# A change to a kernel

A Trainium2 kernel in raw Bass. Each change is traced through the code before it is run; then its result is given, and at the end why.

## The inputs

From the reference program:

~~~python
kernel_name = 'mk_early_fusion_d1_tok_img1024_r4_550f61'
~~~

The reference program's inputs, by name, type and shape:

~~~text
x: float32 [16, 3, 256, 256]
txt: float32 [16, 128, 256]
L0_tok_scharr: float32 [2, 1, 3, 3]
L0_attn_qkv_w: float32 [768, 256]
L0_attn_qkv_b: float32 [768]
L0_attn_proj_w: float32 [256, 256]
L0_attn_proj_b: float32 [256]
L0_ffn_gate_w: float32 [8, 256]
L0_ffn_gate_b: float32 [8]
L0_ffn_w1: float32 [8, 256, 352]
L0_ffn_b1: float32 [8, 352]
L0_ffn_w3: float32 [8, 256, 352]
L0_ffn_b3: float32 [8, 352]
L0_ffn_w2: float32 [8, 352, 256]
L0_ffn_b2: float32 [8, 256]
L0_ffn_sw1: float32 [256, 352]
L0_ffn_sb1: float32 [352]
L0_ffn_sw3: float32 [256, 352]
L0_ffn_sb3: float32 [352]
L0_ffn_sw2: float32 [352, 256]
L0_ffn_sb2: float32 [256]
~~~

## The kernel

This version passes the check below. Parts that the changes do not touch are left out, as marked.

~~~python
from contextlib import ExitStack
import concourse.bass as bass
from concourse import mybir
F32 = mybir.dt.float32
F16 = mybir.dt.float16
U32 = mybir.dt.uint32
I32 = mybir.dt.int32
ALU = mybir.AluOpType
ACT = mybir.ActivationFunctionType
AX = mybir.AxisListType.X
P = 128
IMG = 256
C = 256
KC = C // P
HEADS, HD = 16, 16
QUADS, G = 4, 4
WINDOW = 64
SCALE = HD ** -0.5
# ... lines 19 to 30 left out
BLK = 8
# ... lines 32 to 37 left out
def need(eng, sem, value):
    if not (isinstance(value, int) and value <= 0):
        eng.wait_ge(sem, value)
def program(nc, x, txt, scharr, qkv_w, qkv_b, proj_w, proj_b, gate_w, gate_b, w1, b1, w3, b3, w2, b2,
            sw1, sb1, sw3, sb3, sw2, sb2, k_ident, k_sel, k_own_dx, k_mask_a, k_mask_t, k_aug_k, k_turn_c,
            k_parity, k_before, k_tri, k_ebase, k_tile, out):
# ... lines 44 to 47 left out
    N = T * P
# ... lines 49 to 56 left out
    with ExitStack() as ctx:
# ... lines 58 to 60 left out
        before = sb("before", [P, E, E])
# ... lines 62 to 79 left out
        tile_i = sb("tile_i", [P, E], I32)
        tile_f = sb("tile_f", [P, E])
        back = sb("back", [P, E])
        tile_cum = sb("tile_cum", [1, E])
        tile_red = sb("tile_red", [1, 4, NT])
        tile_tab = sb("tile_tab", [1, 2, NT], I32)
        w1_h = sb("w1_h", [P, EA, KC, HID], F16)
        w1_l = sb("w1_l", [P, EA, KC, HID], F16)
        w3_h = sb("w3_h", [P, EA, KC, HID], F16)
        w3_l = sb("w3_l", [P, EA, KC, HID], F16)
        w2_h = sb("w2_h", [P, EA, HC, C], F16)
        w2_l = sb("w2_l", [P, EA, HC, C], F16)
        with ExitStack() as pa:
            def sa(name, shape, dt=F32):
                return pa.enter_context(nc.sbuf_tensor(name, shape, dt))
            stage = sa("stage", [P, 2 * NW + HC * C])
            nat = stage[:, 0:8 * C].rearrange("p (j c) -> p j c", c=C)
# ... lines 97 to 103 stand in the diff
            taps = sa("taps", [P, 6])
            conv_h = sa("conv_h", [P, 2, 32], F16)
            conv_l = sa("conv_l", [P, 2, 32], F16)
            strip = sa("strip", [P, 2, BLK, IMG], F16)
            bq4 = sa("bq4", [P, 6])
            bv = sa("bv", [P, C])
            pb = sa("pb", [P, C])
            gb = sa("gb", [P, E])
            qkvT_h = sa("qkvT_h", [P, KC, 3 * C], F16)
            qkvT_l = sa("qkvT_l", [P, KC, 3 * C], F16)
            projT_h = sa("projT_h", [P, KC, C], F16)
            projT_l = sa("projT_l", [P, KC, C], F16)
            gateT_h = sa("gateT_h", [P, KC, E], F16)
            gateT_l = sa("gateT_l", [P, KC, E], F16)
            xin = sa("xin", [P, 2, 3, IMG])
            gray = xin[:, :, 0]
            gray_hl = sa("gray_hl", [P, 2, 2, IMG + 2], F16)
# ... lines 121 to 131 left out
            q_n = sa("q_n", [P, 2, N], F16)
            q_h = sa("q_h", [P, 2, 2, N], F16)
            q_l = sa("q_l", [P, 2, N], F16)
            k_h = sa("k_h", [P, 2, N], F16)
            k_l = sa("k_l", [P, 2, N], F16)
            v_pad = sa("v_pad", [P, T, HEADS, 2 * HD])
# ... lines 138 to 142 left out
            mx = sa("mx", [P, 2, T, P], F16)
            k_a = sa("k_a", [P, QUADS, N], F16)
            aug_r = sa("aug_r", [P, N], F16)
            prob = sa("prob", [P, 2, G, N])
# ... lines 147 to 181 left out
            moved = se("moved", [P, E, B * T, 2])
            b2b = se("b2b", [P, E, C])
            xg = se("xg", [P, 2, 2, C])
            xe_h = se("xe_h", [P, 2, KC, TW], F16)
            xe_l = se("xe_l", [P, 2, KC, TW], F16)
            yo = se("yo", [P, 2, 2, C])
            x2c = se("x2c", [P, 2, 2, KC, N], F16)
            h1c = se("h1c", [P, 2, T, C])
            yg = se("yg", [P, 2, T, 2, C])
            idxc = se("idxc", [P, 2, T, 2], U32)
            acc = se("acc", [P, 2, T, C])
            u3 = se("u3", [P, 2, N])
            prd = se("prd", [P, 2, N])
            hs = se("hs", [P, 2, N])
            hT_h = se("hT_h", [P, 2, HC, N], F16)
            hT_l = se("hT_l", [P, 2, HC, N], F16)
        s = {n: ctx.enter_context(nc.semaphore(n)) for n in (
# ... lines 199 to 205 stand in the diff
            "total", "padidx", "padsc", "tab", "tabc",
            "xg0", "xg1", "xT3", "xeh", "xel", "up", "u3", "prod", "silu", "hl", "yps", "yo", "st0", "st1",
            "cx0", "cx1", "ch0", "ch1", "idxc", "g0", "g1", "cup", "cu3", "cprod", "csilu", "chl", "cyps", "gated", "bgated",
            "cacc", "cfirst", "cdone", "co0", "co1")}
        N_CONST, N_CONST2 = 5, 8
        def mm3(out_ap, lh, ll, rh, rl, start, stop):
            nc.tensor.matmul(out_ap, lh, rh, start=start, stop=False)
            nc.tensor.matmul(out_ap, lh, rl, start=False, stop=False)
            return nc.tensor.matmul(out_ap, ll, rh, start=False, stop=stop)
        def row(v):
            return v.rearrange("(a n) -> a n", a=1)
        def rows_of(c):
            return P if c < HC - 1 else HLAST
        def bank_tiles(k):
            return ps[:, FB + k, :].rearrange("p (t d) -> p t d", t=2) if k == 0 else ps[:, FB + 1:FB + 2, 0:C]
        def own_half(v):
            return bass.AP(tensor=v.tensor, offset=v.offset, ap=[v.ap[0], v.ap[1], [4 * HD, HEADS // 2], [3 * HD, 2], [1, HD]])
# ... lines 223 to 246 left out
        def _(sp):
# ... lines 248 to 259 left out
            def strips(n):
                sp.wait_ge(s["gray_st"], 64 + 32 * n + 32)
                for a in range(2):
                    for dx in range(3):
                        line = gray_d[a, 0:DXR, dx:dx + IMG]
                        src = bass.AP(tensor=line.tensor, offset=line.offset, ap=[line.ap[0], [32 * (IMG + 2), BLK], [1, IMG]])
                        sp.dma_start(strip[DXR * dx:DXR * (dx + 1), a], src).then_inc(s["strip"], 16)
            load_x(0)
            sp.dma_start(filt[:, :, :].rearrange("p j n -> p (j n)"), scharr.rearrange("a b c d -> b (a c d)").to_broadcast([P, 18])).then_inc(s["consts_f"], 16)
            for dst, src in ((sel, k_sel), (own_dx, k_own_dx)):
                sp.dma_start(dst[:], src).then_inc(s["consts_f"], 16)
            sp.wait_ge(s["gray_z"], 1)
            for a in range(2):
                sp.dma_start(gray_d[a, 0:1, :], gray_hl[0:1, a, 0, :]).then_inc(s["gray_st"], 16)
                sp.dma_start(gray_d[a, IMG + 1:IMG + 4, :], gray_hl[0:3, a, 0, :]).then_inc(s["gray_st"], 16)
            sp.dma_start(nat[:, 0:6, :], qkv_w.rearrange("(j p) c -> p j c", p=P)).then_inc(s["nat_in"], 16)
            sp.dma_start(ident[:], k_ident).then_inc(s["nat_in"], 16)
            sp.dma_start(nat[:, 6:8, :], proj_w.rearrange("(j p) c -> p j c", p=P)).then_inc(s["nat_in"], 16)
            sp.dma_start(gate_n[:, :], gate_w).then_inc(s["nat_in"], 16)
            sp.dma_start(rows_qb[:, :], qkv_b.rearrange("(j p) -> j p", p=P)).then_inc(s["nat_in"], 16)
            sp.wait_ge(s["pads"], 2)
            for dst, be, bs in ((rows_b1, b1, sb1), (rows_b3, b3, sb3)):
                f = dst[:, :, :].rearrange("e c p -> e (c p)")
                sp.dma_start(f[0:E, 0:HID], be).then_inc(s["rb_in"], 16)
                sp.dma_start(f[E:EA, 0:HID], row(bs)).then_inc(s["rb_in"], 16)
            gray_out(0)
            load_x(1)
            load_txt(0)
# ... lines 288 to 294 stand in the diff
            for dst, src in ((before, k_before), (tri, k_tri), (ebase, k_ebase), (tile_no, k_tile)):
                sp.dma_start(dst[:], src).then_inc(s["consts2"], 16)
            sp.wait_ge(s["strip"], 96)
            gray_out(1)
            sp.wait_ge(s["conv"], 2)
            strips(1)
            def store(n):
                need(sp, s["h1s"], n + 1)
                sp.dma_start(h1_d[n], h1[:, :, :]).then_inc(s["h1_out"], 16)
                need(sp, s["x2l"], n + 1)
                sp.dma_start(x2_d[n], x2[:, :, :, :]).then_inc(s["x2_out"], 16)
            def swap(n, ch):
                sp.wait_ge(s["sum"], 4 * n + 2 * ch + 2)
                need(sp, s["lnd"], 2 * n + ch)
                need(sp, s["aof"], 2 * n + ch)
                for g in range(G):
                    lo, hi = slice(32 * g, 32 * g + HD), slice(32 * g + HD, 32 * g + 2 * HD)
# ... lines 312 to 322 stand in the diff
                    gray_out(i + 2)
# ... lines 324 to 331 stand in the diff
            def rows(dram, r):
                return dram[bass.ds(r, TW), :].rearrange("(t p) d -> p t d", p=P)
            sp.wait_ge(s["total"], 1)
            sp.wait_ge(s["scat"], 96 * B)
            sp.wait_ge(s["x2_out"], 16 * B)
            sp.wait_ge(s["h1_out"], 16 * B)
            sp.wait_ge(s["padidx"], 1)
            for e in range(E):
                behind = sp.value_load(pad_row[0:1, e:e + 1], min_val=0, max_val=E * REGION - TW)
                sp.dma_start(rows(xs_d, behind), zrow[:, :].rearrange("p (a c) -> p a c", a=1).to_broadcast([P, 2, C])).then_inc(s["padsc"], 16)
            sp.wait_ge(s["padsc"], 16 * E)
            sp.wait_ge(s["tab"], 1)
            def load_tile(j, par, used):
                need(sp, s["xT3"], used)
                first = sp.value_load(tile_tab[0:1, 1, bass.ds(j, 1)], min_val=0, max_val=E * REGION - TW)
                sp.dma_start(xg[:, par], rows(xs_d, first)).then_inc(s[f"xg{par}"], 16)
# ... lines 348 to 375 left out
        def _(pe):
# ... lines 377 to 403 left out
            def turn_rows(src, sem):
                for k in range(KC):
                    for t in range(T):
                        last = nc.tensor.transpose(ps[:, FB + k, t * P:(t + 1) * P], src[:, t, k * P:(k + 1) * P], ident[:, :])
                last.then_inc(sem, 1)
            def qk(n, c):
                for k in range(KC):
                    w = slice(c * P, (c + 1) * P)
                    last = mm3(ps[:, FB + (c < 2), 0:N], qkvT_h[:, k, w], qkvT_l[:, k, w], xT_h[:, k, :], xT_l[:, k, :],
                               k == 0, k == KC - 1)
                last.then_inc(s["qk"], 1)
            def by_rows(lh, ll, rh, rl, sem, tiles=range(T)):
                for t in tiles:
                    for k in range(KC):
                        r = slice(t * P, (t + 1) * P)
# ... lines 419 to 422 left out
            def smax(n, q):
                c, pr = q // 2, q % 2
                for at, g in enumerate(ORDER):
                    need(pe, s["exp"], 16 * n + 4 * q - 3 + at)
# ... lines 427 to 430 left out
                for t in range(T):
                    for f in range(2):
                        n0 = t * P + HALF * f
                        lo = max(0, n0 - WINDOW)
                        for g in ORDER:
                            r = slice(32 * g, 32 * g + 32)
                            last = nc.tensor.matmul(ps[HALF * f:HALF * (f + 1), g, (t + 1) * P - (n0 + HALF - lo):(t + 1) * P], q_h[r, pr, c, n0:n0 + HALF],
                                                    k_h[r, c, lo:n0 + HALF], start=False, stop=True, skip_group_check=True)
                last.then_inc(s["smax"], 1)
            def masks(heads):
                for g in heads:
                    nc.tensor.matmul(ps[:, g, 0:N], ident_h[:, :], mask_t[:, :].rearrange("p (a w) -> p a w", a=1).to_broadcast([P, T, P]),
                                     start=True, stop=False, skip_group_check=True)
            def masks_and_turn(n, q):
                pe.wait_ge(s["mx"], 8 * n + 2 * q + 1)
                masks((2, 3))
                pe.wait_ge(s["mx"], 8 * n + 2 * q + 2)
                masks((0, 1))
                for t in range(T):
                    last = nc.tensor.matmul(ps[:, t, N:512], mx[:, q % 2, t, :], ident_h[:, :], start=False, stop=True, skip_group_check=True)
                last.then_inc(s["mxT"], 1)
# ... lines 452 to 458 stand in the diff
                            m0 = j * P + HALF * f
                            w = min(P, N - m0)
                            km, qn = slice(m0, m0 + HALF), slice(m0, m0 + w)
                            for g in ORDER:
                                r = slice(32 * g, 32 * g + 32)
                                kk, qq = ((k_h[r, c, km], q_h[r, pr, c, qn]), (k_l[r, c, km], q_h[r, pr, c, qn]), (k_a[r, q, km], aug_r[r, qn]))[step]
                                last = nc.tensor.matmul(ps[HALF * f:HALF * (f + 1), g, j * P:j * P + w], kk, qq, start=False, stop=step == 2,
                                                        skip_group_check=True)
                last.then_inc(s["st"], 1)
            def attend(n, q):
                need(pe, s["sum"], 4 * n + q)
                pe.wait_ge(s["exp"], 16 * n + 4 * q + G)
                for j in range(T):
                    for f in range(2):
                        m0 = j * P + HALF * f
                        w = min(P, N - m0)
                        for g in range(G):
# ... lines 476 to 478 left out
                last.then_inc(s["av"], 1)
            def gate(n):
                for t in range(T):
                    for k in range(KC):
                        r = slice(t * P, (t + 1) * P)
# ... lines 484 to 495 left out
                last.then_inc(s["pos"], 1)
            def front_x(n):
                pe.wait_ge(s["xn1"], n + 1)
                turn_rows(xn1, s["xT"])
            def value(tiles):
                by_rows(xT_h, xT_l, qkvT_h[:, :, 2 * C:], qkvT_l[:, :, 2 * C:], s["vps"], tiles)
            def tail_logits(n):
                pe.wait_ge(s["x2l"], n + 1)
                gate(n)
            conv(0, 0)
            conv(0, 1)
            pe.wait_ge(s["edge"], 2)
            front_x(0)
            pe.wait_ge(s["xTl"], 1)
            qk(0, 2)
            qk(0, 0)
            pe.wait_ge(s["k_lo"], 1)
# ... lines 513 to 519 stand in the diff
                smax(i, 0)
                if back1:
                    attend(i - 1, 3)
                pe.wait_ge(s["k_lo"], 2 * i + 2)
                pe.wait_ge(s["q_lo"], 2 * i + 2)
                value(range(2))
                masks_and_turn(i, 0)
                value(range(2, T))
                scores(i, 0)
                pe.wait_ge(s["vaug"], 2 * i + 2)
                if back2:
                    position(i - 2)
                if not last:
                    conv(i + 1, 0)
                smax(i, 1)
                attend(i, 0)
                if back2:
                    pe.wait_ge(s["pp"], i - 1)
                if not last:
                    conv(i + 1, 1)
                masks_and_turn(i, 1)
                scores(i, 1)
                if not last:
                    pe.wait_ge(s["edge"], 2 * i + 4)
# ... lines 544 to 550 stand in the diff
                    pe.wait_ge(s["h1"], 2 * i)
                if not last:
                    front_x(i + 1)
                masks_and_turn(i, 2)
                scores(i, 2)
                if not last:
                    pe.wait_ge(s["xTl"], i + 2)
                    qk(i + 1, 2)
                    qk(i + 1, 0)
                smax(i, 3)
                attend(i, 2)
                if not last:
                    pe.wait_ge(s["k_lo"], 2 * i + 3)
                    pe.wait_ge(s["q_lo"], 2 * i + 3)
                if back1:
                    pe.wait_ge(s["xn2"], i)
                    turn_rows(xn2[:, 1 - par], s["xT2"])
                masks_and_turn(i, 3)
                scores(i, 3)
                if back1:
                    tail_logits(i - 1)
                if not last:
                    qk(i + 1, 3)
                if back1:
# ... lines 575 to 581 stand in the diff
            pe.wait_ge(s["pp"], B - 1)
            pe.wait_ge(s["aol"], 2 * B)
            by_rows(aoT_h, aoT_l, projT_h, projT_l, s["pj"])
            pe.wait_ge(s["h1"], 2 * B)
            pe.wait_ge(s["xn2"], B)
            turn_rows(xn2[:, (B - 1) % 2], s["xT2"])
            tail_logits(B - 1)
            pe.wait_ge(s["lgs"], B)
            position(B - 1)
            pe.wait_ge(s["pp"], B)
            nc.tensor.matmul(ps[:, 0, 0:E], tri[:, 1, :], counts[:, :], start=True, stop=True).then_inc(s["total"], 1)
            pe.wait_ge(s["tab"], 1)
            pe.wait_ge(s["w_lo"], 4 * EA)
            def turn_tile(n, par, nth):
                pe.wait_ge(s[f"xg{par}"], nth)
                need(pe, s["xel"], n - 1)
                for t in range(2):
# ... lines 599 to 611 left out
            def down(n, par, t, e, names):
                for c in range(HC):
                    m = rows_of(c)
                    r = slice(t * P, (t + 1) * P)
# ... lines 616 to 663 left out
        def _(act):
# ... lines 665 to 674 left out
            for j in range(8):
                for k in range(KC):
                    at = j * KC + k
                    dst = qkvT_h[:, k, j * P:(j + 1) * P] if j < 6 else projT_h[:, k, (j - 6) * P:(j - 5) * P]
                    nc.scalar.mul(dst, ps[:, at // 4, P * (at % 4):P * (at % 4 + 1)], SCALE if j < 2 else 1.0)
# ... lines 680 to 685 left out
            def root(n, k):
# ... lines 687 to 689 left out
                nc.scalar.activation(lnv[:, k, :], mv[:, k, :, 1], ACT.Ln, bias=eps[:, :]).then_inc(s["lnv" + tag], 1)
                act.wait_ge(s["lnv" + tag], n + 1)
                nc.scalar.activation(rstd[:, k, :], lnv[:, k, :], ACT.Exp, scale=-0.5).then_inc(s["rst" + tag], 1)
            def norm_rows(n, k, src, dst, done):
                act.wait_ge(s["nmr" + str(k + 1)], n + 1)
                for t in range(T):
                    last = nc.scalar.activation(dst[:, t, :], src[:, t, :], ACT.Identity, scale=nwt[:, k, t:t + 1], bias=nmr[:, k, t:t + 1])
                last.then_inc(done, 1)
            def norm1_rows(n):
                need(act, s["xT"], n)
                norm_rows(n, 0, h, xn1, s["xn1"])
            def norm2_rows(n, par):
                need(act, s["scat"], 96 * n - 96)
                norm_rows(n, 1, h1, xn2[:, par], s["xn2"])
            def xt_high(n):
                act.wait_ge(s["xT"], n + 1)
                need(act, s["vps"], n)
# ... lines 707 to 726 stand in the diff
                for g in ORDER:
                    nc.scalar.activation(prob[:, q % 2, g, :], ps[:, g, 0:N], ACT.Exp).then_inc(s["exp"], 1)
            def low_part(n, q):
                act.wait_ge(s["av"], 4 * n + q + 1)
                need(act, s["swap"], 256 * (2 * n + q // 2))
                nc.scalar.copy(sums[:, q % 2, :], ps[:, 4, 0:N]).then_inc(s["low"], 1)
            def row_sums(n, ch):
                act.wait_ge(s["swap"], 256 * (2 * n + ch + 1))
                need(act, s["aof"], 2 * n + ch)
                nc.scalar.activation(rd[:, :], den[:, :], ACT.Ln).then_inc(s["lnd"], 1)
                act.wait_ge(s["lnd"], 2 * n + ch + 1)
                nc.scalar.activation(rd[:, :], rd[:, :], ACT.Exp, scale=-1.0).then_inc(s["rd"], 1)
            def ao_high(n, ch):
                act.wait_ge(s["aof"], 2 * n + ch + 1)
                need(act, s["pj"], n)
                nc.scalar.copy(aoT_h[:, ch, :], aof[:, :]).then_inc(s["aoh"], 1)
            def x2_high(n):
                act.wait_ge(s["xT2"], n + 1)
                need(act, s["x2_out"], 16 * n)
                nc.scalar.copy(x2[:, 0], ps[:, FB:FB + 2, 0:N]).then_inc(s["x2h"], 1)
            def gate_exp(n):
                act.wait_ge(s["lgs"], n + 1)
                nc.scalar.activation(rex[:, :, :], lgs[:, :, :], ACT.Exp).then_inc(s["rexp"], 1)
            gray_high(1)
            root(0, 0)
            norm1_rows(0)
            xt_high(0)
# ... lines 754 to 766 stand in the diff
                low_part(i, 0)
                if back1:
                    row_sums(i - 1, 1)
                if back1:
                    ao_high(i - 1, 1)
                softmax_exp(i, 1)
                if not last:
                    root(i + 1, 0)
                if after_next(i):
                    gray_high(i + 2)
                if not last:
                    norm1_rows(i + 1)
                low_part(i, 1)
                if not last:
                    xt_high(i + 1)
                softmax_exp(i, 2)
                if back1:
                    root(i - 1, 1)
                if not last:
                    k_out(i + 1, 0)
                if back1:
# ... lines 788 to 797 stand in the diff
                softmax_exp(i, 3)
                ao_high(i, 0)
                if back1:
                    gate_exp(i - 1)
            images(act, body)
            low_part(B - 1, 3)
            row_sums(B - 1, 1)
            ao_high(B - 1, 1)
            root(B - 1, 1)
            norm2_rows(B - 1, 1)
            x2_high(B - 1)
            gate_exp(B - 1)
            act.wait_ge(s["tab"], 1)
            def up_bias(n, par, c, e, width, nm):
                m = rows_of(c)
                o = (par + c) % 2
# ... lines 814 to 856 left out
        def _(dve):
# ... lines 858 to 866 left out
            nc.vector.scalar_tensor_tensor(gray, gray, GRAY_R, xin[:, :, 1], ALU.mult, ALU.add).then_inc(s["gsum0"], 1)
            dve.wait_ge(s["gsum0"], 1)
            nc.vector.scalar_tensor_tensor(gray, xin[:, :, 2], GRAY_B, gray, ALU.mult, ALU.add).then_inc(s["gray"], 1)
# ... lines 870 to 876 left out
            link(nc.vector.tensor_reduce(taps[:, :], tap_f[:, :, :], AX, ALU.add))
            link(nc.vector.tensor_scalar(taps[:, :], taps[:, :], 0.5 * GRAY_W[1], None, ALU.mult))
            for q in range(2):
                link(nc.vector.tensor_scalar(conv_f[:, q, :], sel[:, 0, :], taps[:, 3 * q:3 * q + 1], None, ALU.mult))
                for dy in (1, 2):
                    link(nc.vector.scalar_tensor_tensor(conv_f[:, q, :], sel[:, dy, :], taps[:, 3 * q + dy:3 * q + dy + 1], conv_f[:, q, :], ALU.mult, ALU.add))
# ... lines 883 to 887 left out
            for j in range(8):
                for k in range(KC):
                    at = j * KC + k
                    w = slice(j * P, (j + 1) * P) if j < 6 else slice((j - 6) * P, (j - 5) * P)
# ... lines 892 to 897 left out
            def edge_sum(n, f):
# ... lines 899 to 901 left out
                nc.vector.tensor_reduce(h[:, f, :], ps[:, FB + f, :].rearrange("p (q w) -> p w q", q=2), AX, ALU.add, apply_absolute_value=True
                                        ).then_inc(s["edge"], 1)
            def norm_stats(n, k, src):
                tag = str(k + 1)
                need(dve, s["var" + tag], n)
                for t in range(T):
                    ins = nc.vector.bn_stats(stats[:, k, t, :], src[:, t, :])
# ... lines 909 to 914 left out
            def norm_scale(n, k):
# ... lines 916 to 920 left out
                nc.vector.scalar_tensor_tensor(nwt[:, k, :], mv[:, k, :, 1], eps[:, 0:1], nwt[:, k, :], ALU.add, ALU.mult).then_inc(s["nwt" + tag], 1)
                dve.wait_ge(s["nwt" + tag], 3 * n + 2)
                nc.vector.tensor_scalar(nwt[:, k, :], nwt[:, k, :], -0.5, 1.5, ALU.mult, ALU.add).then_inc(s["nwt" + tag], 1)
# ... lines 924 to 934 left out
            def v_out(n):
                dve.wait_ge(s["vps"], n + 1)
                need(dve, s["av"], 4 * n)
                for k, (t0, t1) in enumerate(((0, 2), (2, T))):
                    nc.vector.tensor_tensor(own_half(v_pad[:, t0:t1]), bank_tiles(k).rearrange("p t (a r d) -> p t a r d", a=HEADS // 2, r=2),
                                            bv[:, :].rearrange("p (b a r d) -> p b a r d", b=1, a=HEADS // 2, r=2).to_broadcast(
                                                [P, t1 - t0, HEADS // 2, 2, HD]),
                                            ALU.add).then_inc(s["vaug"], 1)
            def q_low(n, c):
                dve.wait_ge(s["q_ev"], 2 * n + c + 1)
                nc.vector.scalar_tensor_tensor(q_l[:, c, :], ps[:, FB + 1, 0:N], bq4[:, c:c + 1], q_n[:, c, :],
                                               ALU.add, ALU.subtract).then_inc(s["q_lo"], 1)
            def k_low(n, c):
                dve.wait_ge(s["k_hi"], 2 * n + c + 1)
                need(dve, s["st"], 4 * n + 2 * c - 2)
                nc.vector.scalar_tensor_tensor(k_l[:, c, :], ps[:, FB, 0:N], bq4[:, 2 + c:3 + c], k_h[:, c, :],
                                               ALU.add, ALU.subtract).then_inc(s["k_lo"], 1)
            def row_max(n, q):
                need(dve, s["mxT"], 4 * n + q - 1)
                pr = q % 2
                col = HD * (1 - pr)
                dve.wait_ge(s["smax"], 4 * n + q + 1)
                for g in (2, 0):
                    nc.vector.tensor_reduce(mx[:, pr].rearrange("p t (g r) -> p g t r", g=G)[:, g:g + 2, :, col],
                                            ps[:, g:g + 2, 0:N].rearrange("p g (t w) -> p g t w", t=T), AX, ALU.max).then_inc(s["mx"], 1)
            def augment(n, q):
                dve.wait_ge(s["mxT"], 4 * n + q + 1)
                dve.wait_ge(s["q_lo"], 2 * n + q // 2 + 1)
                need(dve, s["st"], 4 * n + q)
                nc.vector.scalar_tensor_tensor(aug_r[:, :].rearrange("p (t w) -> p t w", t=T), q_l[:, q // 2, :].rearrange("p (t w) -> p t w", t=T),
                                               parity[:, q % 2:q % 2 + 1], ps[:, 0:T, N:512], ALU.mult, ALU.subtract).then_inc(s["aug"], 1)
            def total(n, q):
                dve.wait_ge(s["low"], 4 * n + q + 1)
                nc.vector.tensor_tensor(sums[:, q % 2, HALF:N], ps[:, 5, HALF:N], sums[:, q % 2, HALF:N], ALU.add).then_inc(s["sum"], 1)
# ... lines 969 to 972 left out
            def residual(n, par):
# ... lines 974 to 976 left out
                for k, (t0, t1) in enumerate(((0, 2), (2, T))):
                    nc.vector.tensor_tensor(h1[:, t0:t1, :], bank_tiles(k), hp[:, par, t0:t1, :], ALU.add).then_inc(s["h1"], 1)
# ... lines 979 to 1000 left out
            def route_scores(n):
                then = routing(n, 1)
                dve.wait_ge(s["rexp"], n + 1)
                then(nc.vector.tensor_reduce(rsum[:, :], rex[:, :, :], AX, ALU.add))
                then(nc.vector.reciprocal(rinv[:, :], rsum[:, :]))
                then(nc.vector.tensor_tensor(score[:, :, :], rex[:, :, :], per_tile(rinv[:, :], E), ALU.mult))
                then(nc.vector.tensor_tensor(biased[:, :, :], score[:, :, :], gb[:, :].rearrange("p (a e) -> p a e", a=1).to_broadcast([P, T, E]), ALU.add))
                for t in range(T):
                    bi = biased[:, t, :]
                    other = bi.rearrange("p (a e) -> p a e", a=1).to_broadcast([P, E, E])
                    own = bi.rearrange("p (e a) -> p e a", a=1).to_broadcast([P, E, E])
                    nc.vector.tensor_tensor(cmp1[:, t], other, own, ALU.is_gt)
                    ins = nc.vector.tensor_tensor(cmp2[:, t], other, own, ALU.is_equal)
                then(ins)
            def route_choice(n):
# ... lines 1016 to 1018 left out
                then(nc.vector.tensor_tensor(cmp1[:, :, :, :], cmp1[:, :, :, :], cmp2[:, :, :, :], ALU.add))
                then(nc.vector.tensor_reduce(rank[:, :, :], cmp1[:, :, :, :], AX, ALU.add))
# ... lines 1021 to 1025 left out
                then(nc.vector.tensor_reduce(wts[:, bass.ds(n * T, T), :] if not isinstance(n, int) else wts[:, n * T:(n + 1) * T, :],
                                             pickw[:, :, :, :], AX, ALU.add))
# ... lines 1028 to 1035 left out
            def slots(n):
                then = placing(n, 0)
                dve.wait_ge(s["pos"], n + 1)
                then(nc.vector.tensor_tensor(slot[:, :, :], ps[:, FB + 1, N:N + T * E].rearrange("p (t e) -> p t e", t=T),
                                             ebase[:, :].rearrange("p (a e) -> p a e", a=1).to_broadcast([P, T, E]), ALU.add))
                nc.vector.tensor_tensor(pickw[:, :, 0, :], pick[:, :, 0, :], slot[:, :, :], ALU.mult)
                nc.vector.tensor_tensor(pickw[:, :, 1, :], pick[:, :, 1, :], slot[:, :, :], ALU.mult)
                then(nc.vector.tensor_reduce(chosen_n[:, :], chosen[:, :, :].rearrange("p t e -> p e t"), AX, ALU.add))
                nc.vector.tensor_tensor(counts[:, :], counts[:, :], chosen_n[:, :], ALU.add).then_inc(s["pp"], 1)
            def places(n):
                then = placing(n, 2)
                then(nc.vector.tensor_reduce(slot_f[:, :, :], pickw[:, :, :, :], AX, ALU.add))
# ... lines 1048 to 1051 left out
            dve.wait_ge(s["vz"], 1)
# ... lines 1053 to 1058 left out
            dve.wait_ge(s["consts"], 16 * N_CONST)
# ... lines 1060 to 1125 left out
            nc.vector.tensor_tensor(pad_row[:, :], ps[0:1, 0, 0:E], ebase[0:1, :], ALU.add).then_inc(s["padidx"], 1)
            shift_by = TW.bit_length() - 1
            link(nc.vector.tensor_scalar(tile_i[:, :], tot, float(TW - 1), None, ALU.add))
# ... lines 1129 to 1131 left out
            for e in range(1, E):
                link(nc.vector.tensor_tensor(tile_cum[:, e:e + 1], tile_cum[:, e - 1:e], tile_f[0:1, e:e + 1], ALU.add))
# ... lines 1134 to 1138 left out
            link(nc.vector.tensor_reduce(tile_red[:, 0, :], tile_cmp[:, :, :], AX, ALU.add))
            link(nc.vector.tensor_reduce(tile_red[:, 1, :], tile_mul[:, :, :], AX, ALU.add))
# ... lines 1141 to 1146 left out
            link(nc.vector.tensor_tensor(tile_red[:, 3, :], tile_red[:, 3, :], tile_red[:, 1, :], ALU.add))
# ... lines 1148 to 1150 left out
            link(nc.vector.tensor_scalar(back[:, :], tile_f[:, :], float(TW), float(-REGION), ALU.mult, ALU.add))
# ... lines 1152 to 1154 left out
            link(nc.vector.tensor_reduce(place[:, :, :], moved[:, :, :, :].rearrange("p e n k -> p n k e"), AX, ALU.add))
            link(nc.vector.tensor_copy(dest[:, :, :], place[:, :, :]))
            def times(n, par, c, e, width, nm):
# ... lines 1158 to 1163 left out
                nc.vector.scalar_tensor_tensor(prd[0:m, o, 0:width], ps[0:m, 2 * o + 1, 0:width], bias, u3[0:m, o, 0:width],
                                               ALU.add, ALU.mult).then_inc(s[nm + "prod"], 1)
# ... lines 1166 to 1175 left out
            def tile_out(n, par, t, e):
                dve.wait_ge(s["yps"], 2 * n + t + 1)
                if t == 0 and not (isinstance(n, int) and n < 2):
                    dve.wait_ge(s[f"st{par}"], in_slot(n - 2, par))
                nc.vector.tensor_tensor(yo[:, par, t, :], ps[:, 4 + t, 0:C], b2b[:, bass.ds(e, 1), :].rearrange("p a n -> p (a n)"),
                                        ALU.add).then_inc(s["yo"], 1)
# ... lines 1182 to 1217 left out
            def body_c(n, par, last):
                for t in range(T):
# ... lines 1220 to 1226 left out
                    nc.vector.tensor_tensor(acc[:, par, t, :], ps[:, 4 + t, 0:C], h1c[:, par, t, :], ALU.add).then_inc(s["cacc"], 1)
                    if not last:
                        hidden_low(n + 1, 1 - par, t, N, "c")
                dve.wait_ge(s[f"g{par}"], 6 * in_slot(n, par))
                dve.wait_ge(s["cacc"], 3 * n + 3)
                for k in range(2):
                    for t in range(T):
                        w = wts[:, bass.ds(n * T + t, 1), k] if not isinstance(n, int) else wts[:, n * T + t:n * T + t + 1, k]
                        ins = nc.vector.scalar_tensor_tensor(acc[:, par, t, :], yg[:, par, t, k, :], w, acc[:, par, t, :], ALU.mult, ALU.add)
                    if k == 0:
                        ins.then_inc(s["cfirst"], 1)
                        dve.wait_ge(s["cfirst"], n + 1)
                ins.then_inc(s["cdone"], 1)
                if not (isinstance(n, int) and n + 2 >= B):
                    fetch_idx(n + 2, par)
            groups(dve, B, body_c)
        @block.gpsimd
        def _(pool):
            gates = []
            def gate():
# ... lines 1247 to 1252 stand in the diff
                gate()
                nc.gpsimd.tensor_scalar(gray, gray, GRAY_R, None, ALU.mult)
                nc.gpsimd.tensor_scalar(xin[:, :, 2], xin[:, :, 2], GRAY_B, None, ALU.mult).then_inc(s["gsum"], 1)
                pool.wait_ge(s["gsum"], 2 * n - 1)
# ... lines 1257 to 1266 stand in the diff
                need(pool, s["h1"], 2 * n - 2)
                nc.gpsimd.tensor_tensor(hp[:, par], h[:, :, :], pb[:, :].rearrange("p (a c) -> p a c", a=1).to_broadcast([P, T, C]),
                                        ALU.add).then_inc(s["hp"], 1)
            def shared_bias(n):
                pool.wait_ge(s["xn2"], n + 1)
                nc.gpsimd.tensor_tensor(h1[:, :, :], h1[:, :, :], sb2b[:, :].rearrange("p (a c) -> p a c", a=1).to_broadcast([P, T, C]),
                                        ALU.add).then_inc(s["h1s"], 1)
            def ao_low(n, ch):
                pool.wait_ge(s["aoh"], 2 * n + ch + 1)
                need(pool, s["pj"], n)
                nc.gpsimd.tensor_tensor(aoT_l[:, ch, :], aof[:, :], aoT_h[:, ch, :], ALU.subtract).then_inc(s["aol"], 1)
            def gray_low(n):
                pool.wait_ge(s["gray_hi"], n + 1)
                nc.gpsimd.tensor_tensor(gray_hl[:, 1, :, 1:IMG + 1], gray, gray_hl[:, 0, :, 1:IMG + 1], ALU.subtract).then_inc(s["gray_lo"], 1)
            def scatter(n, par):
                pool.wait_ge(s["idx"], (PP_ + 1) * (n + 1))
# ... lines 1283 to 1287 left out
            def weights_in(e):
                a1, a3, a2 = (sw1, sw3, sw2) if e == E else (w1[e], w3[e], w2[e])
                d = stage
                for dst, hi, src in ((d[:, 0:NW].rearrange("p (k n) -> p k n", k=KC), w1_h[:, e], a1.rearrange("(k p) n -> p k n", p=P)),
                                     (d[:, NW:2 * NW].rearrange("p (k n) -> p k n", k=KC), w3_h[:, e], a3.rearrange("(k p) n -> p k n", p=P)),
                                     (d[:, 2 * NW:2 * NW + 2 * C].rearrange("p (k n) -> p k n", k=2), w2_h[:, e, 0:2], a2[0:2 * P].rearrange("(k p) n -> p k n", p=P)),
                                     (d[0:HLAST, 2 * NW + 2 * C:2 * NW + 3 * C], w2_h[0:HLAST, e, 2], a2[2 * P:])):
                    pool.dma_start(dst, src).then_inc(s["w_in"], 16)
                    pool.dma_start(hi, src).then_inc(s["w_in"], 16)
            def weights_split(e, nth, half):
                d = stage
                if half == 0:
                    pool.wait_ge(s["w_in"], 128 * (nth + 1))
                    for w_h, w_l, at in ((w1_h, w1_l, 0), (w3_h, w3_l, NW)):
                        nc.gpsimd.tensor_tensor(w_l[:, e], d[:, at:at + NW].rearrange("p (k n) -> p k n", k=KC), w_h[:, e], ALU.subtract
                                                ).then_inc(s["w_lo"], 1)
                else:
                    nc.gpsimd.tensor_tensor(w2_l[:, e, 0:2], d[:, 2 * NW:2 * NW + 2 * C].rearrange("p (k n) -> p k n", k=2), w2_h[:, e, 0:2], ALU.subtract
                                            ).then_inc(s["w_lo"], 1)
                    nc.gpsimd.tensor_tensor(w2_l[0:HLAST, e, 2], d[0:HLAST, 2 * NW + 2 * C:2 * NW + 3 * C], w2_h[0:HLAST, e, 2], ALU.subtract
                                            ).then_inc(s["w_lo"], 1)
# ... lines 1309 to 1315 stand in the diff
                    ao_low(i - 1, 1)
                if e is not None:
                    weights_split(e, e + 1, 1)
                    if e + 1 < E:
                        weights_in(e + 1)
                if after_next(i):
                    to_gray(i + 2)
                if not last:
                    plus_bias(i + 1, 1 - par)
                if after_next(i):
                    gray_low(i + 2)
                if back2:
                    scatter(i - 2, par)
# ... lines 1329 to 1336 stand in the diff
            pool.wait_ge(s["setup_t"], 1)
            weights_in(E)
# ... lines 1339 to 1345 stand in the diff
            for i in range(B):
                body(i, i % 2, i >= 1, i >= 2, i == B - 1, i if i < E else None)
            ao_low(B - 1, 1)
            scatter(B - 2, 0)
            shared_bias(B - 1)
            scatter(B - 1, 1)
            pool.wait_ge(s["tab"], 1)
            def body_b(j, par, last):
                pool.wait_ge(s["yo"], 2 * j + 2)
                need(pool, s["bgated"], j)
                gate().then_inc(s["bgated"], 1)
                pool.dma_start(ys_d[bass.ds(j * TW, TW), :].rearrange("(t p) d -> p t d", p=P), yo[:, par]).then_inc(s[f"st{par}"], 16)
            groups(pool, NT, body_b)
            pool.wait_ge(s["st0"], 16 * (NT // 2))
            pool.wait_ge(s["st1"], 16 * (NT // 2))
            def gather(n, par):
                pool.wait_ge(s["idxc"], n + 1)
# ... lines 1363 to 1378 left out
def shape_constants(B, T, E):
# ... lines 1380 to 1408 left out
    aug_k = np.zeros((p, QUADS, T * p), np.float16)
    turn_c = np.zeros((p, 2, T, p), np.float16)
    m = np.arange(T * p)
    for g in range(G):
        for q in range(QUADS):
            r = 32 * g + HD * (1 - q % 2)
            sl = slopes[head_of(q, g)]
            aug_k[r, q] = 1
            for j, a in enumerate(parts(sl * m)):
                aug_k[r + 1 + j, q] = a
            for j, a in enumerate(parts(-sl * np.ones(1))):
                aug_k[r + 4 + j, q] = a
        for pr in range(2):
            r = 32 * g + HD * (1 - pr)
            turn_c[:, pr, :, r + 1:r + 4] = -1
            turn_c[:, pr, :, r + 4:r + 7] = -m.reshape(T, p).T[:, :, None]
    par = ((i[:, None] // HD) % 2 == np.arange(2)[None, :]).astype(np.float32)
    before = np.broadcast_to((np.arange(E)[None, :] < np.arange(E)[:, None]).astype(np.float32), (p, E, E)).copy()
# ... lines 1427 to 1432 left out
    return [("ident", eye), ("sel", sel), ("own_dx", own_dx), ("mask_a", mask_a), ("mask_t", mask_t), ("aug_k", aug_k),
            ("turn_c", turn_c), ("parity", par), ("before", before), ("tri", tri), ("ebase", ebase), ("tile", tile)]
# ... lines 1435 to 1451 left out
~~~

## The check

Each version is built for the chip and then run in the instruction-level simulator with its race detector on. The run must end, and the outputs must be finite and agree with the reference within bounds. A version can fail by a data race, a semaphore race, a deadlock, NaN or inf, wrong values, a read of memory that it has not written, or a refusal by the build. The simulator fills memory that was never written with NaN and refuses most reads of bytes that still belong to an earlier tile. The race detector takes semaphore waits and drains, with what follows from them, as order. Queue order serves between TensorE's matmuls and transposes, except in the row-tile case below; on another engine it does not order a compute instruction's write after an earlier compute instruction's read, whatever the distance. It also counts as data races, when nothing orders them, two engines on one PSUM bank and 32-partition quadrant, reads included; two matmuls from different row tiles of one tiling mode into one bank and quadrant; and two Pool instructions in which different Q7 cores both read or both write the same 16 partitions, the cores being counted from each operand's start partition. A wait on an engine's compute instruction covers its earlier compute instructions. Most reads of SBUF or PSUM bytes last written under another tensor's name are refused, padding included.

## Change 1, to the kernel above

~~~diff
--- before.py
+++ after.py
@@ -97,7 +97,6 @@
             ident_h = sa("ident_h", [P, P], F16)
             mask_a = sa("mask_a", [P, HEADS, 2, P], F16)
             mask_t = sa("mask_t", [P, P], F16)
-            aug_k = sa("aug_k", [P, QUADS, N], F16)
             parity = sa("parity", [P, 2])
             filt = sa("filt", [P, 6, 3])
             own_dx = sa("own_dx", [P, 3])
@@ -199,7 +198,7 @@
             "consts", "consts2", "consts_f", "nat_in", "rb_in", "pads", "ones", "ident_h", "setup_t", "setup_h", "setup_l",
             "bias_done", "filt_done", "chain", "w_in", "w_hi", "w_lo",
             "x_in", "txt_in", "gsum", "gsum0", "gray", "gray_hi", "gray_lo", "gray_z", "gray_st", "strip", "conv", "edge", "hp", "var1", "rst1", "xn1", "xT", "xTh", "xTl",
-            "qk", "q_ev", "vps", "vaug", "q_hi", "k_hi", "q_lo", "k_lo", "k_m", "k_au", "smax", "mx", "mxT", "low", "sum", "swap", "aug", "st", "exp", "av",
+            "qk", "q_ev", "vps", "vaug", "k_hi", "q_lo", "k_lo", "k_au0", "k_au1", "q_hi0", "q_hi1", "smax", "mx", "mxT", "low", "sum", "swap", "aug", "st", "exp", "av",
             "vz", "nwt1", "nwt2", "nws1", "nws2", "nmr1", "nmr2", "lnv1", "lnv2", "lnd", "rd", "aof", "aoh", "aol", "pj", "h1", "var2", "rst2", "xn2", "xT2", "x2h", "x2l",
             "lg", "lgs", "rexp", "chosen", "pos", "rt", "pp", "idx", "h1s", "h1_out", "x2_out", "scat",
             "stat1", "stat2",
@@ -288,7 +287,7 @@
             for dst, src in ((mask_a, k_mask_a), (mask_t, k_mask_t)):
                 sp.dma_start(dst[:], src).then_inc(s["consts"], 16)
             strips(0)
-            for dst, src in ((parity, k_parity), (aug_k, k_aug_k), (mx, k_turn_c)):
+            for dst, src in ((parity, k_parity), (k_a, k_aug_k), (mx, k_turn_c)):
                 sp.dma_start(dst[:], src).then_inc(s["consts"], 16)
             for dst, src in ((bv, row(qkv_b[2 * C:3 * C])), (pb, row(proj_b)), (sb2b, row(sb2)), (gb, row(gate_b))):
                 sp.dma_start(dst[:, :], src.to_broadcast([P, src.shape[1]])).then_inc(s["consts2"], 16)
@@ -312,11 +311,23 @@
                     for dst, src in ((den[lo, :], sums[hi, 0, :]), (den[hi, :], sums[lo, 1, :]),
                                      (num[lo, :], sums[lo, 0, :]), (num[hi, :], sums[hi, 1, :])):
                         sp.dma_start(dst, src).then_inc(s["swap"], 16)
+            def halves(n, c):
+                sp.wait_ge(s["q_ev"], 2 * n + c + 1)
+                for pr in range(2):
+                    for g in range(G):
+                        own = slice(32 * g + HD * pr, 32 * g + HD * (pr + 1))
+                        sp.dma_start(q_h[own, pr, c, :], q_n[own, c, :]).then_inc(s[f"q_hi{c}"], 16)
+                sp.wait_ge(s["k_hi"], 2 * n + c + 1)
+                for pr in range(2):
+                    for g in range(G):
+                        own = slice(32 * g + HD * pr, 32 * g + HD * (pr + 1))
+                        sp.dma_start(k_a[own, 2 * c + pr, :], k_h[own, c, :]).then_inc(s[f"k_au{c}"], 16)
             def body(i, par, back1, back2, last):
                 if not last:
                     load_txt(i + 1)
                 if after_next(i):
                     load_x(i + 2)
+                halves(i, 1)
                 if back1:
                     swap(i - 1, 1)
                 if after_next(i):
@@ -324,8 +335,13 @@
                 swap(i, 0)
                 if after_next(i):
                     strips(i + 2)
+                if not last:
+                    halves(i + 1, 0)
                 if back1:
                     store(i - 1)
+            sp.wait_ge(s["vz"], 2)
+            sp.wait_ge(s["consts"], 16 * N_CONST)
+            halves(0, 0)
             images(sp, body)
             swap(B - 1, 1)
             store(B - 1)
@@ -452,7 +468,7 @@
             def scores(n, q):
                 c, pr = q // 2, q % 2
                 pe.wait_ge(s["aug"], 4 * n + q + 1)
-                pe.wait_ge(s["k_au"], 2 * n + c + 1)
+                pe.wait_ge(s[f"k_au{c}"], 128 * (n + 1))
                 for step in range(3):
                     for j in range(T):
                         for f in range(2):
@@ -513,7 +529,7 @@
             pe.wait_ge(s["q_lo"], 1)
             qk(0, 3)
             qk(0, 1)
-            pe.wait_ge(s["q_hi"], 2)
+            pe.wait_ge(s["q_hi0"], 128)
             pe.wait_ge(s["consts"], 16 * N_CONST)
             pe.wait_ge(s["consts2"], 16 * N_CONST2)
             def body(i, par, back1, back2, last):
@@ -544,7 +560,7 @@
                 if back1:
                     pe.wait_ge(s["aol"], 2 * i)
                     by_rows(aoT_h, aoT_l, projT_h, projT_l, s["pj"])
-                pe.wait_ge(s["q_hi"], 4 * i + 4)
+                pe.wait_ge(s["q_hi1"], 128 * (i + 1))
                 smax(i, 2)
                 attend(i, 1)
                 if back1:
@@ -575,7 +591,7 @@
                     pe.wait_ge(s["lgs"], i)
                 if not last:
                     qk(i + 1, 1)
-                    pe.wait_ge(s["q_hi"], 4 * i + 6)
+                    pe.wait_ge(s["q_hi0"], 128 * (i + 2))
             images(pe, body)
             attend(B - 1, 3)
             position(B - 2)
@@ -707,20 +723,13 @@
                 nc.scalar.copy(xT_h[:, :, :], ps[:, FB:FB + 2, 0:N]).then_inc(s["xTh"], 1)
             def k_out(n, c):
                 act.wait_ge(s["qk"], 4 * n + 2 * c + 1)
+                need(act, s[f"k_au{c}"], 128 * n)
                 nc.scalar.activation(k_h[:, c, :], ps[:, FB, 0:N], ACT.Identity, bias=bq4[:, 2 + c:3 + c]).then_inc(s["k_hi"], 1)
             def q_out(n, c):
                 act.wait_ge(s["qk"], 4 * n + 2 * c + 2)
                 need(act, s["q_lo"], 2 * n + c - 1)
+                need(act, s[f"q_hi{c}"], 128 * n)
                 nc.scalar.activation(q_n[:, c, :], ps[:, FB + 1, 0:N], ACT.Identity, bias=bq4[:, c:c + 1]).then_inc(s["q_ev"], 1)
-            def q_high(n, c):
-                act.wait_ge(s["q_ev"], 2 * n + c + 1)
-                for pr in range(2):
-                    nc.scalar.activation(q_h[:, pr, c], q_n[:, c, :], ACT.Copy, scale=parity[:, pr:pr + 1]).then_inc(s["q_hi"], 1)
-            def k_mask(n, c):
-                act.wait_ge(s["k_hi"], 2 * n + c + 1)
-                for pr in range(2):
-                    last = nc.scalar.activation(k_a[:, 2 * c + pr, :], k_h[:, c, :], ACT.Copy, scale=parity[:, pr:pr + 1])
-                last.then_inc(s["k_m"], 1)
             def softmax_exp(n, q):
                 act.wait_ge(s["st"], 4 * n + q + 1)
                 need(act, s["av"], 4 * n + q - 1)
@@ -754,13 +763,9 @@
             act.wait_ge(s["consts"], 16 * N_CONST)
             k_out(0, 0)
             q_out(0, 0)
-            q_high(0, 0)
-            k_mask(0, 0)
             def body(i, par, back1, back2, last):
                 k_out(i, 1)
                 q_out(i, 1)
-                q_high(i, 1)
-                k_mask(i, 1)
                 if back1:
                     low_part(i - 1, 3)
                 softmax_exp(i, 0)
@@ -788,10 +793,7 @@
                     norm2_rows(i - 1, 1 - par)
                 if not last:
                     q_out(i + 1, 0)
-                    q_high(i + 1, 0)
                 row_sums(i, 0)
-                if not last:
-                    k_mask(i + 1, 0)
                 low_part(i, 2)
                 if back1:
                     x2_high(i - 1)
@@ -1247,6 +1249,7 @@
                 gates.append(len(gates))
                 return nc.gpsimd.tensor_tensor(one_p[:, gates[-1]:gates[-1] + 1], zero[:, :], zero[:, :], ALU.add)
             nc.gpsimd.memset(v_pad[:, :, :, :], 1.0).then_inc(s["vz"], 1)
+            nc.gpsimd.memset(q_h[:, :, :, :], 0.0).then_inc(s["vz"], 1)
             pool.wait_ge(s["ones"], 1)
             def to_gray(n):
                 pool.wait_ge(s["x_in"], 32 * n + 32)
@@ -1257,10 +1260,6 @@
                 nc.gpsimd.tensor_tensor(gray, gray, xin[:, :, 1], ALU.add).then_inc(s["gsum"], 1)
                 pool.wait_ge(s["gsum"], 2 * n)
                 nc.gpsimd.tensor_tensor(gray, gray, xin[:, :, 2], ALU.add).then_inc(s["gray"], 1)
-            def k_aug(n, c):
-                pool.wait_ge(s["k_m"], 2 * n + c + 1)
-                nc.gpsimd.tensor_tensor(k_a[:, 2 * c:2 * c + 2, :], k_a[:, 2 * c:2 * c + 2, :], aug_k[:, 2 * c:2 * c + 2, :], ALU.add
-                                        ).then_inc(s["k_au"], 1)
             def plus_bias(n, par):
                 pool.wait_ge(s["edge"], 2 * n + 2)
                 pool.wait_ge(s["txt_in"], 16 * n + 16)
@@ -1309,7 +1308,6 @@
                     pool.wait_ge(s["w_lo"], 4 * (nth + 1))
             PP_ = 4
             def body(i, par, back1, back2, last, e):
-                k_aug(i, 1)
                 if e is not None:
                     weights_split(e, e + 1, 0)
                 if back1:
@@ -1329,8 +1327,6 @@
                 ao_low(i, 0)
                 if back1:
                     shared_bias(i - 1)
-                if not last:
-                    k_aug(i + 1, 0)
             gray_low(0)
             to_gray(1)
             gray_low(1)
@@ -1339,7 +1335,6 @@
             pool.wait_ge(s["consts2"], 16 * N_CONST2)
             pool.wait_ge(s["consts"], 16 * N_CONST)
             plus_bias(0, 0)
-            k_aug(0, 0)
             weights_split(E, 0, 0)
             weights_split(E, 0, 1)
             weights_in(0)
~~~

### Trace

1. The hunks, in order.
- Tile `aug_k` goes; later `sa` addresses move down.
- Semaphores `q_hi`, `k_m`, `k_au` go; `k_au0`, `k_au1`, `q_hi0`, `q_hi1` come.
- SP loads `k_aug_k` straight into `k_a`.
- SP gets `halves(n, c)`: 8 DMAs `q_n`→`q_h`, 8 DMAs `k_h`→`k_a`. It is placed before the loop (0,0), in the body (i,1) and late in the body (i+1,0). New waits are `vz` 2 and `consts` 80 before `halves(0, 0)`, and `q_ev` and `k_hi` inside `halves`.
- PE waits become `k_au{c}` 128(n+1), `q_hi0` 128, `q_hi1` 128(i+1), `q_hi0` 128(i+2).
- ACT: `k_out` and `q_out` gain a `need`; `q_high` and `k_mask` and their calls go.
- Pool: a memset of `q_h` increments `vz`; `k_aug` and its three calls go.

2. Layout. The old `k_a` was `k_h` times parity plus `aug_k`. Parity for `pr` is 1 where `(i // HD) % 2 == pr`, rows 32g+16pr to 32g+16pr+15. The new `own = slice(32 * g + HD * pr, ...)` names those rows. The constants sit at `r = 32 * g + HD * (1 - q % 2)`, rows r to r+6, in the other half. For q = 2c+pr, `q % 2` is pr, so the DMA overwrites only rows whose constant was zero. Example q=3, g=1: own rows 48–63, constants 32–38. `k_a` and the constant are both fp16 `[P, QUADS, N]`. Values equal the old ones.

3. `q_h` layout. `q_h[own, pr, c, :]` gets the own half and the other half must be zero. `memset(q_h, 0.0)` covers all of it once, and no printed line writes the other half again. Source and destination are both fp16, 16 partitions by N, so nothing casts; the Trainium skill allows a cast only from GpSimd. The last dim is contiguous and partitions come from dim 0. Legal.

4. First writes. Could a DMA land before the memset or the constants? SP waits `vz` 2 and `consts` 16*5 before `halves(0, 0)`, and every later `halves` follows in SP's program. The `consts` DMAs are mask_a, mask_t, parity, k_a, mx: five, matching `N_CONST`. PE reaches the zeros through `q_hi0` and `q_hi1`, whose DMAs follow the `vz` wait, and it also waits `consts` itself. DVE's `vz` 1 wants `v_pad`; that memset is Pool's first `vz` increment and the `q_h` memset follows on the same queue, so value 1 still means `v_pad`.

5. Counts. Each of the four semaphores receives 2·4·16 = 128 per image. Image 0: `q_hi0` 128 before `smax(0,0)`; `q_hi1` 128·1 before `smax(0,2)`. Image 1: end of body 0 waits `q_hi0` 256, the second round. Last image: no wait for a next round, and `q_hi1` is 128·B. `scores(n,q)` waits `k_au{c}` 128(n+1), so c=0 and c=1 each complete. Each wait demands the full round total, as the Trainium skill requires in "DMA: Bandwidth & Descriptors", where only the full increment means the data landed.

6. Can rounds mix on one semaphore? Round n+1 on `q_hi0` is issued after `q_ev` 2n+3, raised by `q_out(n+1,0)`, which first waited `q_hi0` 128(n+1). Round n is therefore complete. PE's wait for that value came at the end of body n-1, before it issued `qk(n+1,0)`. For `k_au{c}`, `k_out(n+1,c)` needs 128(n+1), and PE's own wait in `scores` precedes `qk(n+1,·)`. No mixing.

7. Overwrites.
- `q_n`: read by `q_low` and by DMA. `q_out(n,c)` needs `q_lo` 2n+c-1, which is `q_low(n-1,c)`, and `q_hi{c}` 128n.
- `k_h`: read by PE, `k_low` and DMA. `k_out(n,c)` waits `qk`, which on PE follows the previous image's `scores` for that c and a `k_lo` wait (2i+2), and needs `k_au{c}` 128n.
- `q_h[.., c]` and `k_a[2c..]` by DMA: PE readers are `smax` and `scores` for q = 2c and 2c+1. For c=0, `qk(i+1,2)` and `qk(i+1,0)` come after `scores(i,2)`; for c=1, `qk(i+1,3)` and `qk(i+1,1)` come after `scores(i,3)`. The chain is PE `qk` → ACT `q_ev`/`k_hi` → SP → DMA. Closed.

8. Did the removed waits guard anything else? PE's old `q_hi` wait also covered ACT's read of bank FB+1. PE still waits `q_lo` 2i+2 before `value`, and `q_low` itself waits `q_ev`; FB is covered by `k_lo` after `k_hi`. Thus neither bank is refilled early. `smax` reads `k_h`, guarded by `k_lo` 2i+3 (next image, c=0) and 2i+2 (c=1). Pool's old `k_m` waits stood before `weights_split`, `ao_low`, `plus_bias` and `scatter`, which wait on `w_in`, `aoh`/`pj`, `edge`/`txt_in`/`h1` and `idx` themselves. ACT's removed self waits served only the removed copies.

9. Deadlock on SP, which is now in the critical path. Body i: `halves(i,1)` waits `q_ev` 2i+2, from ACT's first work in body i, after `qk(i,1)` at the end of PE's body i-1. That PE point needs `aol` and `lgs` of older images, fed by `swap(i-2,1)` and `store(i-3)` from earlier SP bodies, and `q_hi1`, `k_au0` and `k_au1` from `halves(i-1,0)` and `halves(i-1,1)`, also in an earlier body or the preamble. `swap(i-1,1)` comes after, and it depends on `attend(i-1,3)` in PE's body i, after `smax(i,0)`; `smax(i,0)` needs only `q_hi0` of image i. No cycle.

10. `halves(i+1,0)` sits after `swap(i,0)` and `strips(i+2)`. It waits `q_ev` 2i+3 from `q_out(i+1,0)`, before which ACT passes `row_sums(i-1,1)` (needs `swap(i-1,1)`, already issued), `softmax_exp(i,2)`, `root(i-1,1)` and `norm2_rows(i-1)`. ACT's `row_sums(i,0)`, which wants `swap(i,0)`, comes after `q_out`, and that swap is issued anyway. `swap(i,0)` wants `sum` 4i+2, from `attend(i,1)`, which follows `q_hi1` from `halves(i,1)`: earlier on SP. Does anything before `q_out(i+1,0)` need the later `store(i-1)`? `x2_high(i-1)` needs `x2_out` 16(i-1), the store of i-2. The residual's wait is left out. PE waits `h1` 2i before `front_x(i+1)`, and overwriting `h1` for image i-1 plausibly needs only the store of image i-2, which SP's body i-1 issues.
Preamble: `halves(0,0)` needs `qk(0,0)`, fed by conv 0 and `load_txt(0)`; both precede it, and `strips(1)` waits only `conv` 2. Last image: the `not last` guard skips image B.

11. `strips(i+2)` overwriting `strip`: `conv(i+1,1)` precedes `attend(i,1)` on PE, which feeds `swap(i,0)`; that order is untouched.

12. Later phase. The `se` tiles reuse this memory. The last DMAs into `q_h` and `k_a` are waited on by PE at `q_hi1` 128B and `k_au1` 128B, before `total`, which orders the printed later phase. The left-out setup tiles could be views over `q_h` or `k_a`; no printed line shows one. Semaphores grow by one, and space shrinks.

13. Weighing. No fault was found. The riskiest new access is the DMA reading `q_n` and `k_h` while ACT refills them, closed by `need(act, s[f"q_hi{c}"], 128 * n)` and `need(act, s[f"k_au{c}"], 128 * n)`. Next is the DMA overwrite of `q_h`/`k_a` under PE reads, closed through `qk`. The remaining risk lies in left-out lines. The forecast is that the version passes.

Verdict before the run: it passes the check (chance of passing: 87 in 100).

### Result

The version passed the check.

## Why change 1 passed

A near version failed with a semaphore race:

~~~text
SemaphoreRace: SP (I-138) increments semaphore 140:q_hi from 128 to 144 and is not ordered after PE (I-2035)'s wait for it >= 128, which can be met by SP (I-114) (incremented it to 16), SP (I-115) (incremented it to 32), SP (I-116) (incremented it to 48), SP (I-117) (incremented it to 64), SP (I-118) (incremented it to 80), SP (I-119) (incremented it to 96), SP (I-120) (incremented it to 112), SP (I-121) (incremented it to 128) and also by SP (I-115) (incremented it to 32), SP (I-116) (incremented it to 48), SP (I-117) (incremented it to 64), SP (I-118) (incremented it to 80), SP (I-119) (incremented it to 96), SP (I-120) (incremented it to 112), SP (I-121) (incremented it to 128) and this u [cut]
~~~

From that version to this one:

~~~diff
--- before.py
+++ after.py
@@ -199,5 +199,5 @@
             "bias_done", "filt_done", "chain", "w_in", "w_hi", "w_lo",
             "x_in", "txt_in", "gsum", "gsum0", "gray", "gray_hi", "gray_lo", "gray_z", "gray_st", "strip", "conv", "edge", "hp", "var1", "rst1", "xn1", "xT", "xTh", "xTl",
-            "qk", "q_ev", "vps", "vaug", "q_hi", "k_hi", "q_lo", "k_lo", "k_au", "smax", "mx", "mxT", "low", "sum", "swap", "aug", "st", "exp", "av",
+            "qk", "q_ev", "vps", "vaug", "k_hi", "q_lo", "k_lo", "k_au0", "k_au1", "q_hi0", "q_hi1", "smax", "mx", "mxT", "low", "sum", "swap", "aug", "st", "exp", "av",
             "vz", "nwt1", "nwt2", "nws1", "nws2", "nmr1", "nmr2", "lnv1", "lnv2", "lnd", "rd", "aof", "aoh", "aol", "pj", "h1", "var2", "rst2", "xn2", "xT2", "x2h", "x2l",
             "lg", "lgs", "rexp", "chosen", "pos", "rt", "pp", "idx", "h1s", "h1_out", "x2_out", "scat",
@@ -317,10 +317,10 @@
                     for g in range(G):
                         own = slice(32 * g + HD * pr, 32 * g + HD * (pr + 1))
-                        sp.dma_start(q_h[own, pr, c, :], q_n[own, c, :]).then_inc(s["q_hi"], 16)
+                        sp.dma_start(q_h[own, pr, c, :], q_n[own, c, :]).then_inc(s[f"q_hi{c}"], 16)
                 sp.wait_ge(s["k_hi"], 2 * n + c + 1)
                 for pr in range(2):
                     for g in range(G):
                         own = slice(32 * g + HD * pr, 32 * g + HD * (pr + 1))
-                        sp.dma_start(k_a[own, 2 * c + pr, :], k_h[own, c, :]).then_inc(s["k_au"], 16)
+                        sp.dma_start(k_a[own, 2 * c + pr, :], k_h[own, c, :]).then_inc(s[f"k_au{c}"], 16)
             def body(i, par, back1, back2, last):
                 if not last:
@@ -469,5 +469,5 @@
                 c, pr = q // 2, q % 2
                 pe.wait_ge(s["aug"], 4 * n + q + 1)
-                pe.wait_ge(s["k_au"], 128 * (2 * n + c + 1))
+                pe.wait_ge(s[f"k_au{c}"], 128 * (n + 1))
                 for step in range(3):
                     for j in range(T):
@@ -530,5 +530,5 @@
             qk(0, 3)
             qk(0, 1)
-            pe.wait_ge(s["q_hi"], 128)
+            pe.wait_ge(s["q_hi0"], 128)
             pe.wait_ge(s["consts"], 16 * N_CONST)
             pe.wait_ge(s["consts2"], 16 * N_CONST2)
@@ -561,5 +561,5 @@
                     pe.wait_ge(s["aol"], 2 * i)
                     by_rows(aoT_h, aoT_l, projT_h, projT_l, s["pj"])
-                pe.wait_ge(s["q_hi"], 128 * (2 * i + 2))
+                pe.wait_ge(s["q_hi1"], 128 * (i + 1))
                 smax(i, 2)
                 attend(i, 1)
@@ -592,5 +592,5 @@
                 if not last:
                     qk(i + 1, 1)
-                    pe.wait_ge(s["q_hi"], 128 * (2 * i + 3))
+                    pe.wait_ge(s["q_hi0"], 128 * (i + 2))
             images(pe, body)
             attend(B - 1, 3)
@@ -724,10 +724,10 @@
             def k_out(n, c):
                 act.wait_ge(s["qk"], 4 * n + 2 * c + 1)
-                need(act, s["k_au"], 128 * (2 * n + c - 1))
+                need(act, s[f"k_au{c}"], 128 * n)
                 nc.scalar.activation(k_h[:, c, :], ps[:, FB, 0:N], ACT.Identity, bias=bq4[:, 2 + c:3 + c]).then_inc(s["k_hi"], 1)
             def q_out(n, c):
                 act.wait_ge(s["qk"], 4 * n + 2 * c + 2)
                 need(act, s["q_lo"], 2 * n + c - 1)
-                need(act, s["q_hi"], 128 * (2 * n + c - 1))
+                need(act, s[f"q_hi{c}"], 128 * n)
                 nc.scalar.activation(q_n[:, c, :], ps[:, FB + 1, 0:N], ACT.Identity, bias=bq4[:, c:c + 1]).then_inc(s["q_ev"], 1)
             def softmax_exp(n, q):
~~~

The weakest place is the completion count of the `q_n`→`q_h` copies. In the near version both chunks raised one `q_hi`. PE's first wait there was `pe.wait_ge(s["q_hi"], 128)`, issued after `qk(0, 1)`. `halves(0, 1)` needs only `q_ev` 2, which follows that `qk`, and ACT's `need` for chunk 1 of image 0 was 128·0, so it was skipped. Nothing ordered the next eight DMAs after the wait or after the eight increments it counted. The message shows this: SP I-138 takes `q_hi` from 128 to 144 unordered with PE I-2035's wait, and increments without I-114 could also meet it.

Here `.then_inc(s[f"q_hi{c}"], 16)` gives each chunk its own semaphore. The next increments on `q_hi0` belong to the next image. They follow `q_out(n+1, 0)`, hence `qk(n+1, 0)`, which PE issues after its wait for 128(n+1), and they follow ACT's `need(act, s[f"q_hi{c}"], 128 * n)`. `q_hi1` is closed likewise by PE's wait before `smax(i, 2)`. The same split of `k_au` removes a likely similar race (not run alone).

The deciding rule comes from the message, and the DMA skill page agrees: increments beyond those a wait counts must be ordered after the wait or after the increments it counted, since otherwise a later DMA can fill the count. The eight DMAs of one chunk may share theirs, because each wait asks for their full total.

On a chip. No chip run of this version is shown, and a pass in the simulator leaves that open.

The trace in hindsight. The forecast was right, and step 6 decided it: it orders each next round after both PE's and ACT's waits on the same semaphore.

Step 10, "`strips(1)` waits only `conv` 2", is false: `strips` itself first waits `gray_st` 64+32·1+32 = 128, and that count comes from the four preamble DMAs that follow SP's `gray_z` wait and from `gray_out`, all outside the halves. Step 10 also offers "`x2_high(i-1)` needs `x2_out`" as work before `q_out(i+1, 0)`; ACT issues `x2_high(i - 1)` after `q_out`, `row_sums(i, 0)` and `low_part(i, 2)`. Step 9's "`smax(i,0)` needs only `q_hi0` of image i" is too narrow: `smax` also waits on `exp`, at 16·i - 3 + `at` for q = 0, which is the last softmax of image i-1. That softmax needs `scores(i - 1, 3)` and hence `halves(i - 1, 1)` from an earlier SP body. None of these changes the absence of a cycle.

Step 10's residual and `h1` overwrite ("plausibly") and step 12's aliasing of setup tiles rested on left-out lines. The pass settles both for the checker.

To carry over. When copies by an engine become several DMAs that count on a semaphore, check for every wait that the next increments of that semaphore are ordered after that wait or after the increments it counted. If a second round is ordered after neither, as with two chunks of one image here, each needs its own semaphore, or the second round has to be put in that order, for example by an added wait, unless the wait asks for the full total of both.
